# A change to a kernel

A Trainium2 kernel in raw Bass. Each change is traced through the code before it is run; then its result is given, and at the end why.

## The inputs

From the reference program:

~~~python
kernel_name = 'mk_adj_preln_d4_adj_128_d39bb3'
~~~

The reference program's inputs, by name, type and shape:

~~~text
x: float32 [8192, 128]
adj: float32 [8192, 8192]
L0_gnn_t: float32 [1]
L0_gnn_alpha: float32 [1]
L0_gnn_W: float32 [128, 128]
L0_gnn_b: float32 [128]
L1_gnn_W: float32 [128, 128]
L2_gnn_W: float32 [128, 128]
L2_gnn_b: float32 [128]
L3_gnn_W: float32 [128, 128]
L3_gnn_b: float32 [128]
~~~

## The kernel

This version passes the check below. Parts that the changes do not touch are left out, as marked.

~~~python
import concourse.bass as bass
from concourse import mybir
from contextlib import ExitStack
P = 128
TPG = 4
GROUP = TPG * P
PIECE = 512
SLOTS = 4
TOPK = 32
PREFIX = 64
NEAR = 4
ROUNDS_ALL = TOPK // 8
NEAR_OWN, NEAR_POOL = 3, 12
FAR_OWN, FAR_POOL = 6, 22
NEAR_CUTS = [5, 6, 8, NEAR_POOL]
FAR_CUTS = [12, 14, 17, FAR_POOL]
STRIDE = 8320
NAT = 4
CT = 4
SGG = 2
LN_EPS = 1e-5
fp32 = mybir.dt.float32
u32 = mybir.dt.uint32
u16 = mybir.dt.uint16
i32 = mybir.dt.int32
ALU = mybir.AluOpType
ACT = mybir.ActivationFunctionType
AX = mybir.AxisListType
RMAX = bass.bass_isa.ReduceOp.max
FAR_BELOW = -3.0e38
NOT_HERE = -3.0e37
class Steps:
    def __init__(self, engine, semaphore, carrier):
        self.engine, self.semaphore, self.carrier = engine, semaphore, carrier
        self.base, self.turn, self.per, self.k = 0, None, 0, 0
    def value(self, k):
        return self.base + k if self.turn is None else self.turn * self.per + (self.base + k)
    def mark(self, instruction):
        instruction.then_inc(self.semaphore, 1)
        self.k += 1
        return self.k
    def settle(self, k=None, tell=None):
        self.engine.wait_ge(self.semaphore, self.value(self.k if k is None else k))
        if tell is not None:
            self.engine.sem_inc(tell, 1)
        elif self.turn is not None:
            self.engine.sem_inc(self.carrier, 1)
    def link(self, instruction, tell=None):
        self.mark(instruction)
        self.settle(tell=tell)
    def enter(self, turn, per):
        self.base, self.turn, self.per, self.k = self.base + self.k, turn, per, 0
    def leave(self, turns):
        assert self.k == self.per, (self.k, self.per)
        self.base, self.turn, self.k = self.base + turns * self.per, None, 0
def build(nc, x, adj, alpha, w0, b0, w1, w2, b2, w3, b3, out):
    N = x.shape[0]
    NT = N // P
    NG = NT // TPG
    NPC = N // PIECE
    BPP = PIECE // P
    NP = NT // 2
    K4 = NPC // SLOTS
    NSG = NG // SGG
    TSG = TPG * SGG
    SGW = GROUP * SGG
    CHUNKS = NT // CT
    ROW = P + 1
    SPANS = [(0, 3), (3, 6), (6, 8)]
    NEAR_GROUPS = [[], [0], [1, 2, 3], [4, 5, 6], [7, 8, 9], [10, 11, 12], [13, 14, 15], []]
    PREPS = [(0, 3), (3, 6), (6, 9), (9, 12), (12, 16)]
    UNIT_GAP = 12
    PAIRS = NG * NP
    NPIECES = NG * NPC
    NKEY = 3
    KROWS = 2
    GBG = 8
# ... lines 78 to 83 left out
    HEAD = PREFIX + 1
    table = nc.dram_tensor("h_table", (HEAD + N, P), fp32).ap()
    near_table = table[0:HEAD + NEAR * PIECE, :]
    table_v = table[HEAD:HEAD + N, :].rearrange("(t p) f -> p t f", p=P)
    turned = nc.dram_tensor("adj_turned", (NG, NP, P, 2 * GROUP), fp32).ap()
    turned_v = turned.rearrange("(s h) k p (b x) -> s k p b h x", h=SGG, b=2)
    ctx = ExitStack()
    with ctx:
        def sb(name, shape, dt=fp32):
            return ctx.enter_context(nc.sbuf_tensor(name, shape, dt))
        def pb(name, shape):
            return ctx.enter_context(nc.psum_tensor(name, shape, fp32))
        def sem(name):
            return ctx.enter_context(nc.semaphore(name))
        X = sb("X", [P, NT, P])
        HB = sb("HB", [P, NT, ROW])
        H = HB[:, :, 0:P]
        GR = sb("GR", [P, NT, ROW])
        G = GR[:, :, 0:P]
        AGG = H
        D = sb("D", [P, 9 * 1024])
        PIECES = sb("PIECES", [P, max(SLOTS * TPG * PIECE, N)])
        ATS = sb("ATS", [P, NAT, 2 * GROUP])
        AT = [ATS[:, i, :] for i in range(NAT)]
        HT = sb("HT", [P, 2, GROUP])
# ... lines 109 to 114 left out
        W = [sb(f"W{i}", [P, P]) for i in range(4)]
        bias = sb("bias", [P, 3, P])
        alph = sb("alph", [P, 2])
        IDXN = sb("IDXN", [P, NT, 1 + NEAR_OWN], u16)
        IDXF = sb("IDXF", [P, NT, FAR_OWN], u16)
        POOLN = sb("POOLN", [P, NG, NEAR_POOL], u16)
        POOLF = sb("POOLF", [P, NG, FAR_POOL], u16)
        idx_own = [sb(f"idx_own{i}", [P, TPG * FAR_OWN], u32) for i in range(2)]
        idx_pool = [sb(f"idx_pool{i}", [P, FAR_POOL], u32) for i in range(2)]
        aside = [0]
        def later(n):
            aside[0] += n
            assert aside[0] <= PIECE
            return iota[:, aside[0] - n:aside[0]]
        keep = [later(TPG * FAR_POOL).rearrange("p (r k) -> p r k", r=TPG) for _ in range(2)]
        over = later(5 * FAR_POOL).rearrange("p (a k) -> p a k", a=5)
        fidx_row = later(TOPK)
        OWNM = sb("OWNM", [P, NT])
        own4 = sb("own4", [P, TPG])
        RS = sb("RS", [P, NT])
        DEN = sb("DEN", [P, NT])
        FLAGS = sb("FLAGS", [P, 3, NG])
        CTL = sb("CTL", [1, 4, NT], i32)
        sm = sb("sm", [P, 14, NT])
        DINV = sb("DINV", [P, NT])
        R2 = sb("R2", [P, NT])
        RSP = sb("RSP", [P, NT])
        EPSR = sb("EPSR", [P, NT])
        s4 = sb("s4", [P, 14, TPG])
        f8 = sb("f8", [P, 8])
        fidx = sb("fidx", [P, TOPK], u32)
        pfxn = sb("pfxn", [HEAD, P])
        nothing = sb("nothing", [P, FAR_OWN])
        no_key = sb("no_key", [P, FAR_POOL])
        IDXG = sb("IDXG", [P, NT, TOPK], u16)
        idx_extra = sb("idx_extra", [P, TOPK], u32)
        tsc = sb("tsc", [P, 2, 6])
        eps_col = sb("eps_col", [P, 1])
        pieces = [PIECES[:, i * TPG * PIECE:(i + 1) * TPG * PIECE].rearrange("p (r x) -> p r x", r=TPG)
                  for i in range(SLOTS)]
        slot_v = [PIECES[:, i * 2 * SGW:(i + 1) * 2 * SGW].rearrange("p (b h x) -> p b h x", b=2, h=SGG)
                  for i in range(SLOTS)]
        wide = [PIECES[:, i * 2 * SGW:(i + 1) * 2 * SGW].rearrange("p (b x) -> p b x", b=2) for i in range(SLOTS)]
        SQ = D[:, 0:N].rearrange("p (t f) -> p t f", f=P)
        def slots(first, count):
            return D[:, first * P:(first + count) * P].rearrange("p (k f) -> p k f", f=P)
        OWN_N, OWN_F = TPG * (1 + NEAR_OWN), TPG * FAR_OWN
        near_own = [slots(i * OWN_N, OWN_N) for i in range(2)]
        near_pool = [slots(2 * OWN_N + i * NEAR_POOL, NEAR_POOL) for i in range(2)]
        near_kept = slots(2 * (OWN_N + NEAR_POOL), NEAR_POOL)
        far_own = [slots(i * OWN_F, OWN_F) for i in range(2)]
        far_pool = slots(2 * OWN_F, FAR_POOL)
        extra = slots(0, TOPK)
        pfx = D[:, 71 * P:72 * P].rearrange("p (k f) -> p k f", f=PREFIX)
        FLAGR = D[:, N:N + 3 * NG].rearrange("p (a t) -> p a t", t=NG)
        ctlf = D[0:1, N + 3 * NG:N + 7 * NG].rearrange("p (a t) -> p a t", t=NG)
        flat = ATS[:, :, :].rearrange("p i x -> p (i x)")
        GB = flat.rearrange("p (g r f) -> p g r f", r=TPG, f=P)
        Hc = [flat[:, i * CT * ROW:(i + 1) * CT * ROW].rearrange("p (t f) -> p t f", f=ROW) for i in range(2)]
        far_kept = flat[:, 2 * CT * ROW:2 * CT * ROW + FAR_POOL * P].rearrange("p (k f) -> p k f", f=P)
        gmax, pmax = agg4[:, 0, :], agg4[:, 1, :]
        xc = agg4[:, 2:4, :]
        CW = NPC * 8
        at = [0]
        def part(n):
            at[0] += n
            assert at[0] <= D.shape[1]
            return D[:, at[0] - n:at[0]]
        cand = [part(TPG * CW).rearrange("p (c r e) -> p c r e", r=TPG, e=8) for _ in range(2)]
        cbase = part(TPG * NPC)
        pos = part(TPG * CW).rearrange("p (c r e) -> p c r e", r=TPG, e=8)
        keys = part(TPG * CW).rearrange("p (c r e) -> p c r e", r=TPG, e=8)
        zero = part(TPG * PREFIX).rearrange("p (r k) -> p r k", r=TPG)
        zcum = part(TPG * PREFIX).rearrange("p (r k) -> p r k", r=TPG)
        ones = part(PREFIX)
        top = part(TPG * 16).rearrange("p (r k) -> p r k", r=TPG)
        topd = part(TPG * 16).rearrange("p (r k) -> p r k", r=TPG)
        taken = part(TPG * 16).rearrange("p (r k) -> p r k", r=TPG)
# ... lines 193 to 195 left out
        KEY = [part(TPG * PIECE).rearrange("p (r x) -> p r x", r=TPG) for _ in range(NKEY)]
# ... lines 197 to 203 left out
        def narrow(n):
            scratch[0] += n
            assert scratch[0] <= psY.shape[1]
            return psY[:, scratch[0] - n:scratch[0]]
        s4p = narrow(14 * TPG).rearrange("p (k r) -> p k r", r=TPG)
        e4p = narrow(2 * TPG).rearrange("p (k r) -> p k r", r=TPG)
# ... lines 210 to 212 left out
        def sum4(r):
            return (psA, psN)[r // 2][:, (r % 2) * ROW:(r % 2 + 1) * ROW]
        def sum4_rows(h):
            return (psA, psN)[h][:, 0:2 * ROW].rearrange("p (r f) -> p r f", f=ROW)
        junk_tile = junk_rows[:, :]
        banks = [[psT[i][:, 0:GROUP], psT[i][:, GROUP:2 * GROUP], (psA, psN)[i]] for i in range(2)]
        def acc(i, r):
            return banks[i][r // 3][:, (r % 3) * ROW:(r % 3 + 1) * ROW]
        def acc_rows(i, n):
            count = SPANS[n][1] - SPANS[n][0]
            return banks[i][n][:, 0:count * ROW].rearrange("p (r f) -> p r f", f=ROW)
        def opens(r):
            return any(r == first for first, _ in SPANS)
        def closes(r):
            return any(r == end - 1 for _, end in SPANS)
        s_load = sem("s_load")
        s_ident = sem("s_ident")
# ... lines 230 to 232 left out
        weights_transposed = sem("weights_transposed")
        carrier = {e: sem(f"carrier_{e}") for e in ("dve", "act", "pe", "sp", "pool")}
        dve_step = sem("dve_step")
        pick_step = sem("pick_step")
# ... lines 237 to 262 left out
        pair_stored = [sem(f"pair_stored{i}") for i in range(NAT)]
        piece_multiplied = sem("piece_multiplied")
        sg_copied = sem("sg_copied")
        squared = sem("squared")
        sums_squared = sem("sums_squared")
        h2_ready = sem("h2_ready")
        pj_turned = sem("pj_turned")
        pj_copied = sem("pj_copied")
        pj_out = sem("pj_out")
        pj_taken = sem("pj_taken")
        prefix_t = sem("prefix_t")
        prefix_scanned = sem("prefix_scanned")
        prefix_n = sem("prefix_n")
        prefix_ready = sem("prefix_ready")
        head_stored = sem("head_stored")
        table_stored = [sem(f"table_stored{s}") for s in range(NSG)]
        idx_staged = sem("idx_staged")
        near_gathered = [sem(f"near_gathered{i}") for i in range(2)]
        far_own_gathered = [sem(f"far_own_gathered{i}") for i in range(2)]
        far_pool_gathered = sem("far_pool_gathered")
        far_pool_free = sem("far_pool_free")
        pool_kept = sem("pool_kept")
        pool_reduced = sem("pool_reduced")
        merged = sem("merged")
        extra_constants = sem("extra_constants")
        extra_staged = sem("extra_staged")
        extra_gathered = [sem(f"extra_gathered{i}") for i in range(2)]
        extra_reduced = sem("extra_reduced")
        x_ready = sem("x_ready")
        rooted = sem("rooted")
        scaled = sem("scaled")
        tiles_made = sem("tiles_made")
        sums_added = sem("sums_added")
        out_scaled = sem("out_scaled")
        out_taken = sem("out_taken")
        x_done = sem("x_done")
        s_out = sem("s_out")
        block = ctx.enter_context(nc.Block())
        LOADS = 9 * 16
        HALF = [slice(0, NT // 2), slice(NT // 2, NT)]
        UNITS = NG
        STORED = 16 * (PAIRS // NAT)
        def pause(count):
            for _ in range(count):
                yield
        FULL_N = 16 * (OWN_N + NEAR_POOL)
        PIECES_L1 = NSG * NP
        def prep_rows(first, end):
            return sm[:, :, 0:(end - first) * TPG] if end == NG else smp[:, :, 0:(end - first) * TPG]
        def tiles_of(A, g):
            return A[:, bass.ds(g * TPG, TPG)]
        def loaded(q):
            return 16 * (NG * K4 + q // SLOTS + 1)
        @block.sync
        def _(sp):
            sp.dma_start(X[:, :, :], x_v).then_inc(s_load, 16)
            sp.dma_start(wnat[:, 0, :], w0).then_inc(s_load, 16)
            sp.dma_start(wnat[:, 1, :], w2).then_inc(s_load, 16)
            sp.dma_start(W[1][:, :], w1).then_inc(s_load, 16)
            sp.dma_start(W[3][:, :], w3).then_inc(s_load, 16)
            for n, b in enumerate((b0, b2, b3)):
                sp.dma_start(bias[:, n, :], b.partition_broadcast(P)).then_inc(s_load, 16)
            sp.dma_start(alph[:, 0:1], alpha.partition_broadcast(P)).then_inc(s_load, 16)
            def general_rows():
                sp.wait_ge(ctl_ready, 1)
                any_general = sp.value_load(CTL[0:1, 3, 0:1], min_val=0, max_val=1)
                with sp.If(any_general > 0):
                    with sp.Fori(0, NT) as t:
                        general = sp.value_load(CTL[0:1, 2, bass.ds(t, 1)], min_val=0, max_val=1)
                        sp.wait_ge(row_used, t + 1)
                        sp.sem_inc(carrier["sp"], 1)
                        with sp.If(general > 0):
                            sp.dma_start(D[:, 0:N], adj_rows[bass.ds(t, 1), :, :]).then_inc(row_loaded, 16)
                        with sp.Else():
                            sp.dma_start(D[0:16, 0:8], adj_rows[0, 0:16, 0:8]).then_inc(row_loaded, 16)
            def store_pairs(n):
                for K in (2 * n, 2 * n + 1):
                    sp.wait_ge(pair_copied, K + 1)
                    sp.dma_start(turned[K // NP, K % NP, :, :], AT[K % NAT]).then_inc(pair_stored[K % NAT], 16)
            for n in range(NPIECES):
                if n >= SLOTS:
                    store_pairs(n - SLOTS)
                    sp.wait_ge(pair_transposed, 2 * (n - SLOTS + 1))
                    sp.wait_ge(masked, 2 * (n - SLOTS + 1))
                    if (n - SLOTS) % NPC == 0:
                        sp.wait_ge(scanned, 2 * (n - SLOTS) + 1)
                sp.dma_start(pieces[n % SLOTS], adj_v[n // NPC, n % NPC, :, :, :]).then_inc(piece_loaded[n % SLOTS], 16)
            for n in range(NPIECES - SLOTS, NPIECES):
                store_pairs(n)
            def load_wide(q, s, k):
                sp.wait_ge(piece_multiplied, q + 1)
                sp.dma_start(slot_v[q % SLOTS], turned_v[s, k, :, :, :, :]).then_inc(piece_loaded[q % SLOTS], 16)
            sp.wait_ge(pair_transposed, PAIRS)
            sp.wait_ge(masked, 2 * NPIECES)
            for s in range(NSG):
                for i in range(NAT):
                    sp.wait_ge(pair_stored[i], STORED * (s + 1) // NSG)
                for k in range(NP):
                    load_wide(s * NP + k, s, k)
                if s == 0:
                    general_rows()
            for c in range(CHUNKS):
                for s in range(NSG):
                    for kk in range(2):
                        n = (c * NSG + s) * 2 + kk
                        load_wide(PIECES_L1 + n, s, 2 * c + kk)
            for k in range(2):
                sp.wait_ge(x_done, k + 1)
                sp.dma_start(out_v[:, HALF[k], :], X[:, HALF[k], :]).then_inc(s_out, 16)
            sp.wait_ge(s_out, 32)
        @block.gpsimd
        def _(pool):
# ... lines 375 to 382 left out
            pool.memset(nothing[:, :], float(PREFIX)).then_inc(extra_constants, 1)
            pool.memset(IDXG[:, :, :], PREFIX).then_inc(extra_constants, 1)
            pool.memset(no_key[:, :], 0.0).then_inc(extra_constants, 1)
            pool.wait_ge(extra_constants, 3)
            pool.memset(pfxn[PREFIX:HEAD, :], FAR_BELOW).then_inc(extra_constants, 1)
            pool.wait_ge(pass_ready, 1)
            pool.memset(ones, 1.0).then_inc(pick_constants, 1)
            pool.memset(taken, -7.0).then_inc(pick_constants, 1)
            pool.iota(row_base, [[STRIDE, TPG]], base=-PREFIX, channel_multiplier=0,
                      allow_small_or_imprecise_dtypes=True).then_inc(pick_constants, 1)
            pool.iota(cbase, [[PIECE, NPC], [STRIDE, TPG]], base=0, channel_multiplier=0,
                      allow_small_or_imprecise_dtypes=True).then_inc(pick_constants, 1)
            for n in range(NPIECES):
                for r in range(TPG):
                    key = KEY[n % NKEY][:, r, :]
                    if r % KROWS == 0:
                        pool.wait_ge(masked, 2 * n + r // KROWS + 1)
                    pool.tensor_tensor(key, key, iota[:, :], ALU.mult).then_inc(keyed, 1)
            pool.wait_ge(flags_ready, 1)
            pool.partition_all_reduce(FLAGR[:, :, :].rearrange("p a t -> p (a t)"),
                                      FLAGS[:, :, :].rearrange("p a t -> p (a t)"), P, RMAX)\
                .then_inc(flags_reduced, 1)
            def gather(slot, rows, index, done, inc):
                pool.indirect_dma_start(slot, None, rows, bass.IndirectOffsetOnAxis(ap=index, axis=0)).then_inc(done, inc)
            def pool_gathers(ring, rows, index, n, cuts, done):
                def leaf(count):
                    most = ring.shape[1]
                    for k in range(count):
                        share = most * (k + 1) // count - most * k // count
                        gather(ring[:, k, :], rows, index[:, k:k + 1], done, 16 * share)
                if len(cuts) == 1:
                    leaf(cuts[0])
                    return
                with pool.If(n < cuts[0] + 1):
                    leaf(cuts[0])
                with pool.Else():
                    pool_gathers(ring, rows, index, n, cuts[1:], done)
            pool.wait_ge(ctl_ready, 1)
            for s in range(SGG):
                pool.wait_ge(table_stored[s], 16)
            pool.wait_ge(head_stored, 16)
            with pool.Fori(0, NG // 2) as i:
                for par in range(2):
                    n = pool.value_load(CTL[0:1, 0, bass.ds(i * 2 + par, 1)], min_val=1, max_val=NEAR_POOL)
                    pool.wait_ge(idx_staged, i * 2 + (par + 1))
                    pool.sem_inc(carrier["pool"], 1)
                    for k in range(OWN_N):
                        gather(near_own[par][:, k, :], near_table, idx_own[par][:, k:k + 1], near_gathered[par], 16)
                    pool_gathers(near_pool[par], near_table, idx_pool[par], n, NEAR_CUTS, near_gathered[par])
            for s in range(SGG, NSG):
                pool.wait_ge(table_stored[s], 16)
            any_general = pool.value_load(CTL[0:1, 3, 0:1], min_val=0, max_val=1)
            with pool.If(any_general > 0):
                with pool.Fori(0, NT) as t:
                    pool.wait_ge(extra_staged, t + 1)
                    pool.sem_inc(carrier["pool"], 1)
                    for k in range(TOPK):
                        gather(extra[:, k, :], table, idx_extra[:, k:k + 1], extra_gathered[k % 2], 16)
                    for i in range(2):
                        pool.wait_ge(extra_gathered[i], t * (8 * TOPK) + 8 * TOPK)
                        pool.sem_inc(carrier["pool"], 1)
                pool.wait_ge(extra_reduced, NT)
            with pool.Fori(0, NG // 2) as i:
                for par in range(2):
                    n = pool.value_load(CTL[0:1, 1, bass.ds(i * 2 + par, 1)], min_val=1, max_val=FAR_POOL)
                    pool.wait_ge(idx_staged, i * 2 + (NG + par + 1))
                    pool.sem_inc(carrier["pool"], 1)
                    for k in range(OWN_F):
                        gather(far_own[par][:, k, :], table, idx_own[par][:, k:k + 1], far_own_gathered[par], 16)
                    pool.wait_ge(far_pool_free, i * 2 + (par + 1))
                    pool.sem_inc(carrier["pool"], 1)
                    pool_gathers(far_pool, table, idx_pool[par], n, FAR_CUTS, far_pool_gathered)
        @block.tensor
        def _(pe):
            pe.wait_ge(s_load, LOADS)
            pe.wait_ge(ident_ready, 3)
            nc.tensor.transpose(psX[:, 0:P], wnat[:, 0, :], ident[:, :])
            nc.tensor.transpose(psX[:, P:2 * P], wnat[:, 1, :], ident[:, :]).then_inc(weights_transposed, 1)
            def project(n, w):
                with pe.Fori(0, NG // 2) as i:
                    for h in range(2):
                        pe.wait_ge(staged, i * 2 + (n * NG + h + 1))
                        for r in range(TPG):
                            last = nc.tensor.transpose(psT[h][:, r * P:(r + 1) * P],
                                                       AT[h][:, r * P:(r + 1) * P], ident[:, :])
                        last.then_inc(stage_read, 1)
                    for h, ps in enumerate((psX, psY)):
                        pe.wait_ge(hT_copied, i * 2 + (n * NG + h + 1))
                        pe.wait_ge(proj_out, i * 2 + (n * NG + h + 1))
                        for r in range(TPG):
                            last = nc.tensor.matmul(ps[:, r * P:(r + 1) * P],
                                                    AT[h][:, GROUP + r * P:GROUP + (r + 1) * P], W[w][:, :],
                                                    start=True, stop=True)
                        last.then_inc(projected, 1)
            def turn_pair(K):
                n, h = K // 2, K % 2
                if h == 0:
                    pe.wait_ge(piece_loaded[n % SLOTS], 16 * (n // SLOTS + 1))
                if K >= 2:
                    pe.wait_ge(pair_copied, K - 1)
                for b in range(2):
                    x0 = h * 2 * P + b * P
                    for r in range(TPG):
                        last = nc.tensor.transpose(psT[h][:, b * GROUP + r * P:b * GROUP + (r + 1) * P],
                                                   pieces[n % SLOTS][:, r, x0:x0 + P], ident[:, :])
                last.then_inc(pair_transposed, 1)
            def add_pair(K):
                g, k = K // NP, K % NP
                pe.wait_ge(pair_copied, K + 1)
                if g and k == 0:
                    pe.wait_ge(agg_copied, g)
                for b in range(2):
                    j = 2 * k + b
                    for r in range(TPG):
                        last = nc.tensor.matmul(sum4(r), AT[K % NAT][:, b * GROUP + r * P:b * GROUP + (r + 1) * P],
                                                HB[:, j, :], start=(j == 0 and r % 2 == 0),
                                                stop=(j == NT - 1 and r % 2 == 1))
                last.then_inc(pair_used, 1)
            def turn_h1(u, b):
                pe.wait_ge(h1_ready, b + 1)
                if u and b < len(PREPS) - 1:
                    pe.wait_ge(pj_taken, u)
                elif u:
                    pe.wait_ge(pj_copied, u)
                for r in range(TPG):
                    last = nc.tensor.transpose(psX[:, r * P:(r + 1) * P], G[:, u * TPG + r, :], ident[:, :])
                last.then_inc(pj_turned, 1)
            def project_h1(u, b):
                pe.wait_ge(pj_copied, u + 1)
                if u:
                    pe.wait_ge(pj_taken, u)
                for r in range(TPG):
                    last = nc.tensor.matmul((psX if b < len(PREPS) - 1 else psY)[:, r * P:(r + 1) * P], HT[:, u % 2, r * P:(r + 1) * P], W[1][:, :],
                                            start=True, stop=True)
                last.then_inc(pj_out, 1)
# ... lines 518 to 531 left out
            def turn_h2(u):
                pe.wait_ge(h2_ready, u + 1)
                pe.wait_ge(pj_copied, UNITS + u)
                for r in range(TPG):
                    last = nc.tensor.transpose(psX[:, r * P:(r + 1) * P], AGG[:, u * TPG + r, :], ident[:, :])
                last.then_inc(pj_turned, 1)
            def project_h2(u):
                pe.wait_ge(pj_copied, UNITS + u + 1)
                pe.wait_ge(pj_taken, UNITS + u)
                if u == SGG:
                    pe.wait_ge(prefix_ready, 1)
                for r in range(TPG):
                    last = nc.tensor.matmul(psY[:, r * P:(r + 1) * P], HT[:, u % 2, r * P:(r + 1) * P], W[2][:, :],
                                            start=True, stop=True)
                last.then_inc(pj_out, 1)
            def turn_prefix():
                pe.wait_ge(pj_taken, UNITS + 1)
                pe.wait_ge(pj_copied, UNITS + SGG)
                nc.tensor.transpose(psX[:, 0:PREFIX], AGG[0:PREFIX, 0, :], ident[0:PREFIX, 0:PREFIX])\
                    .then_inc(prefix_t, 1)
            def turn_prefix_back():
                pe.wait_ge(pj_taken, UNITS + SGG)
                pe.wait_ge(prefix_scanned, 1)
                nc.tensor.transpose(psY[0:PREFIX, P:2 * P], pfx[:, 1, :], ident[:, :]).then_inc(prefix_n, 1)
            def turned_pass():
                pe.wait_ge(pair_copied, PAIRS)
                pe.wait_ge(agg_copied, NG)
                for s in range(NSG):
                    for k in range(NP):
# ... lines 561 to 575 left out
                        if s == 0:
                            first, end = PREPS[-1]
                            for u in range(first, end):
                                if k == 9 + 2 * (u - first):
                                    turn_h1(u, len(PREPS) - 1)
                                if k == 10 + 2 * (u - first):
                                    project_h1(u, len(PREPS) - 1)
                        if s:
                            k0 = 20 if s <= 2 else 24
# ... lines 585 to 641 left out
        def _(act):
            st = Steps(act, act_step, carrier["act"])
            asked = [0]
            def wait_job():
                asked[0] += 1
                act.wait_ge(for_act, asked[0])
            def job(out, in_, func, **kw):
                wait_job()
                nc.scalar.activation(out, in_, func, **kw).then_inc(from_act, 1)
            def project(n):
                with act.Fori(0, NG // 2) as i:
                    for h in range(2):
                        act.wait_ge(stage_read, i * 2 + (n * NG + h + 1 + 2))
                        act.wait_ge(projected, i * 2 + (n * NG + h + 1))
                        act.sem_inc(carrier["act"], 1)
                        nc.scalar.activation(AT[h][:, GROUP:2 * GROUP], psT[h][:, 0:GROUP], ACT.Copy)\
                            .then_inc(hT_copied, 1)
            def copy_pair(K):
                act.wait_ge(pair_transposed, K + 1)
                if K >= NAT:
                    act.wait_ge(pair_used, K - NAT + 1)
                    act.wait_ge(pair_stored[K % NAT], 16 * (K // NAT))
                nc.scalar.activation(AT[K % NAT], psT[K % 2][:, :], ACT.Copy).then_inc(pair_copied, 1)
            def mask(K):
                n, rows = K // 2, slice(K % 2 * KROWS, (K % 2 + 1) * KROWS)
                act.wait_ge(piece_loaded[n % SLOTS], 16 * (n // SLOTS + 1))
                if n >= NKEY:
                    act.wait_ge(scanned, K - 2 * NKEY + 1)
                nc.scalar.activation(KEY[n % NKEY][:, rows, :], pieces[n % SLOTS][:, rows, :], ACT.Sign)\
                    .then_inc(masked, 1)
            def copy_sums(g):
                act.wait_ge(pair_used, (g + 1) * NP)
                if g:
                    act.wait_ge(x_updated, g)
                for h in range(2):
                    t = g * TPG + 2 * h
                    nc.scalar.activation(RS[:, t:t + 2], sum4_rows(h)[:, :, P], ACT.Copy)
                    last = nc.scalar.activation(agg4[:, 2 * h:2 * h + 2, :], sum4_rows(h)[:, :, 0:P], ACT.Copy,
                                                scale=alph[:, 0:1])
                last.then_inc(agg_copied, 1)
# ... lines 682 to 684 left out
                def square(row, t):
                    st.mark(nc.scalar.activation(junk_tile, G[:, t, :], ACT.Square, accum_out=sm[:, row, t:t + 1]))
                    st.settle()
# ... lines 688 to 741 left out
            def squares_of(A, row, tiles):
                for t in tiles:
                    st.mark(nc.scalar.activation(junk_tile, A[:, t, :], ACT.Square, accum_out=sm[:, row, t:t + 1]))
                    st.settle()
            def take_sums(s):
                act.wait_ge(piece_multiplied, SLOTS + (s + 1) * NP)
                for r in range(TSG):
                    t = s * TSG + r
                    st.mark(nc.scalar.activation(junk_tile, acc(s % 2, r)[:, 0:P], ACT.Square,
                                                 accum_out=sm[:, 2, t:t + 1]))
                    st.settle()
                for n, (first, end) in enumerate(SPANS):
                    ts = slice(s * TSG + first, s * TSG + end)
                    nc.scalar.activation(DEN[:, ts], acc_rows(s % 2, n)[:, :, P], ACT.Copy)
                    last = nc.scalar.activation(AGG[:, ts, :], acc_rows(s % 2, n)[:, :, 0:P], ACT.Copy)
                last.then_inc(sg_copied, 1)
            def l1_rows(s):
# ... lines 759 to 792 left out
                if first == 0:
# ... lines 794 to 798 left out
                    act.wait_ge(extra_constants, 4)
                    nc.scalar.dma_start(table[0:HEAD, :], pfxn[:, :]).then_inc(head_stored, 16)
            def l3_tile(t):
                c, par = t // CT, t % 2
# ... lines 803 to 825 left out
            def squares(A):
                for k in range(2):
                    job(SQ[:, HALF[k], :], A[:, HALF[k], :], ACT.Square)
            def layernorm():
                squares(H)
                job(sm[:, 1, :], sm[:, 0, :], ACT.Sqrt)
# ... lines 832 to 854 left out
            def clip_rows(u):
                act.wait_ge(out_taken, u + 1)
                tiles = range(u * TPG, (u + 1) * TPG)
                st.mark(nc.scalar.activation(AGG[:, u * TPG:(u + 1) * TPG, :], AGG[:, u * TPG:(u + 1) * TPG, :],
                                             ACT.Relu))
                st.settle()
                squares_of(AGG, 2, tiles)
# ... lines 862 to 873 left out
        def _(dve):
            v = nc.vector
            st = Steps(dve, dve_step, carrier["dve"])
            link, mark, settle = st.link, st.mark, st.settle
            asked = [0]
            def S(k, ts=slice(0, NT)):
                return sm[:, k, ts]
            def tell_act(n=1):
                asked[0] += n
                dve.sem_inc(for_act, n)
            def answered():
                dve.wait_ge(from_act, asked[0])
            def ask():
                tell_act()
                answered()
            def by_row(a, n=NT):
                return a.unsqueeze(2).to_broadcast([P, n, P])
            def by_feature(n):
                return bias[:, n, :].unsqueeze(1).to_broadcast([P, NT, P])
            def group_bias(n):
                return bias[:, n, :].unsqueeze(1).to_broadcast([P, TPG, P])
            def layernorm():
                link(v.tensor_reduce(S(0), X[:, :, :], AX.X, ALU.add))
                link(v.tensor_scalar(S(0), S(0), -1.0 / P, None, ALU.mult))
                link(v.tensor_tensor(H[:, :, :], X[:, :, :], by_row(S(0)), ALU.add))
                squares(0)
                link(v.tensor_scalar(S(0), S(0), 1.0 / P, LN_EPS, ALU.mult, ALU.add))
                ask()
                link(v.reciprocal(S(1), S(1)))
                link(v.scalar_tensor_tensor(H[:, :, :], H[:, :, :], 0.0, by_row(S(1)), ALU.max, ALU.mult))
            def squares(k):
                first = asked[0]
                tell_act(2)
                for n, half in enumerate(HALF):
                    dve.wait_ge(from_act, first + n + 1)
                    mark(v.tensor_reduce(sm[:, k, half], SQ[:, half, :], AX.X, ALU.add))
                settle()
            def artanh_asks(y, ts=slice(0, NT)):
                a, q = S(12, ts), S(11, ts)
                link(v.tensor_scalar(q, y, -1.0, 1.0, ALU.mult, ALU.add))
                link(v.reciprocal(q, q))
                link(v.scalar_tensor_tensor(a, y, 1.0, q, ALU.add, ALU.mult))
                tell_act()
            def artanh_ends(out, y, ts=slice(0, NT)):
                q, y2, m = S(11, ts), S(10, ts), S(9, ts)
                link(v.tensor_tensor(y2, y, y, ALU.mult))
                link(v.tensor_scalar(q, y2, 1.0 / 13, None, ALU.mult))
                for k in (11, 9, 7, 5, 3):
                    link(v.scalar_tensor_tensor(q, q, 1.0 / k, y2, ALU.add, ALU.mult))
                link(v.scalar_tensor_tensor(q, q, 1.0, y, ALU.add, ALU.mult))
                link(v.tensor_scalar(m, y, 0.25, None, ALU.is_lt))
                answered()
                link(v.scalar_tensor_tensor(q, S(13, ts), -0.5, q, ALU.mult, ALU.add))
                link(v.tensor_tensor(q, q, m, ALU.mult))
                link(v.scalar_tensor_tensor(out, S(13, ts), 0.5, q, ALU.mult, ALU.add))
            def artanh(out, y):
                artanh_asks(y)
                artanh_ends(out, y)
            def project(n, src, dest):
                def stage(i, h):
                    dve.wait_ge(stage_read, i * 2 + (n * NG + h + 1))
                    dve.sem_inc(carrier["dve"], 1)
                    v.tensor_copy(AT[h][:, 0:GROUP], tiles_of(src, i * 2 + h)).then_inc(staged, 1)
                def take(i, h, g):
                    dve.wait_ge(projected, i * 2 + (n * NG + h + 1 + 2))
                    dve.sem_inc(carrier["dve"], 1)
                    ps = (psX, psY)[h][:, :].rearrange("p (r f) -> p r f", f=P)
                    v.tensor_copy(g, ps).then_inc(proj_out, 1)
# ... lines 942 to 951 left out
            def small_of(g):
                return s4p if g < NG - 1 else s4
            def pick(g):
                found = cand[g % 2]
# ... lines 956 to 992 left out
                for part_of, to, _ in parts:
# ... lines 994 to 996 left out
                    yield
                for part_of, to, count in parts:
                    pk.mark(v.tensor_copy(taken[:, :, to:to + count], top[:, :, to:to + count]))
                pk.settle()
                for part_of, to, _ in parts:
# ... lines 1002 to 1005 left out
                for pool_of, left, rounds in ((pooln, kn, 2), (poolf, kfar, 3)):
                    for rd in range(rounds):
# ... lines 1008 to 1010 left out
                        yield
                pk.mark(v.tensor_copy(POOLN[:, g, :], pooln[:, 0:NEAR_POOL]))
                pk.mark(v.tensor_copy(POOLF[:, g, :], poolf[:, 0:FAR_POOL]))
                pk.mark(v.tensor_reduce(s4[:, 9, :], pos[:, near, :, :].rearrange("p c r e -> p r c e"), AX.XY, ALU.add))
                pk.mark(v.tensor_reduce(sp[:, 8, :], pos[:, far, :, :].rearrange("p c r e -> p r c e"), AX.XY, ALU.add))
# ... lines 1016 to 1040 left out
                yield
                pk.mark(v.scalar_tensor_tensor(sp[:, 9, 0:1], FLAGS[:, 0, g:g + 1], NEAR_POOL + 0.5, sp[:, 9, 0:1],
                                               ALU.is_gt, ALU.max))
                pk.mark(v.scalar_tensor_tensor(topd, top, 0.0, topd, ALU.is_gt, ALU.mult))
                pk.settle()
                yield
                pk.mark(v.scalar_tensor_tensor(FLAGS[:, 2, g:g + 1], FLAGS[:, 1, g:g + 1], FAR_POOL + 0.5, sp[:, 9, 0:1],
                                               ALU.is_gt, ALU.max))
                for into, (_, to, count) in zip((IDXN[:, ts, 1:], IDXF[:, ts, :]), parts):
                    pk.mark(v.tensor_tensor(into, topd[:, :, to:to + count],
                                            sp[:, 3, :].unsqueeze(2).to_broadcast([P, TPG, count]), ALU.add))
                pk.settle()
            def update(g):
# ... lines 1054 to 1070 left out
            def prepare(first, end):
                ts = slice(first * TPG, end * TPG)
                n = (end - first) * TPG
                rows = prep_rows(first, end)
                def T(k):
                    return rows[:, k, :]
                def U(k):
                    return sm[:, k, ts]
                yield from pause(5)
                link(v.tensor_reduce(T(0), X[:, ts, :], AX.X, ALU.add))
# ... lines 1081 to 1102 left out
                y, ys, q, y2, m = T(5), U(1), T(11), U(10), U(9)
                link(v.tensor_scalar(rows[:, 2:4, :], sm[:, 7:9, ts], 1e-15, None, ALU.max))
                mark(v.tensor_scalar(ys, T(2), 1.0 - 1e-5, None, ALU.min))
                link(v.tensor_scalar(y, T(2), 1.0 - 1e-5, None, ALU.min))
# ... lines 1107 to 1180 left out
            def general_form():
                STEPS = 3 * ROUNDS_ALL + 7
                any_general = dve.value_load(CTL[0:1, 3, 0:1], min_val=0, max_val=1)
                with dve.If(any_general > 0):
                    ge = Steps(dve, general_step, carrier["dve"])
                    with dve.Fori(0, NG) as g:
                        ge.enter(g, STEPS * TPG)
                        for r in range(TPG):
                            t = bass.ds(g * TPG + r, 1)
                            general = dve.value_load(CTL[0:1, 2, t], min_val=0, max_val=1)
                            dve.wait_ge(row_loaded, g * (16 * TPG) + 16 * (r + 1))
                            dve.sem_inc(carrier["dve"], 1)
                            with dve.If(general > 0):
                                row = D[:, 0:N]
# ... lines 1195 to 1211 left out
            def stage_list(q):
# ... lines 1213 to 1235 left out
                settle(tell=idx_staged)
            def pool_max(out, ring, kept, mask, n, cuts, done):
                def leaf(count):
                    if done:
                        dve.wait_ge(pool_reduced, done)
                    v.tensor_tensor(kept[:, 0:count, :], ring[:, 0:count, :],
                                    mask[:, 0:count].unsqueeze(2).to_broadcast([P, count, P]), ALU.add).then_inc(pool_kept, 1)
                    dve.wait_ge(pool_kept, done + 1)
                    v.tensor_reduce(out, kept[:, 0:count, :].rearrange("p k f -> p f k"), AX.X, ALU.max)\
                        .then_inc(pool_reduced, 1)
# ... lines 1246 to 1252 left out
            def near_group(g):
                par, base = g % 2, GB[:, g % GBG, :, :]
                n = dve.value_load(CTL[0:1, 0, g:g + 1], min_val=1, max_val=NEAR_POOL)
                dve.wait_ge(near_gathered[par], FULL_N * (g // 2 + 1))
                if g == 0:
                    for i in range(NAT):
# ... lines 1259 to 1269 left out
            def merge_base(g):
                dve.wait_ge(table_stored[g // SGG], 16)
                if g == 0:
                    dve.wait_ge(head_stored, 16)
                for r in range(TPG):
                    t = g * TPG + r
                    mark(v.scalar_tensor_tensor(AGG[:, t, :], AGG[:, t, :], OWNM[:, t:t + 1], GB[:, g % GBG, r, :],
                                                ALU.add, ALU.max))
                settle()
# ... lines 1279 to 1294 left out
            def far_tile(t):
# ... lines 1296 to 1300 left out
                if r == 0:
                    dve.wait_ge(far_own_gathered[par], 16 * OWN_F * (g // 2 + 1))
                dve.sem_inc(carrier["dve"], 1)
                link(v.tensor_reduce(gmax, far_own[par][:, r * FAR_OWN:(r + 1) * FAR_OWN, :].rearrange("p k f -> p f k"),
                                     AX.X, ALU.max))
                link(v.tensor_tensor(gmax, gmax, AGG[:, t, :], ALU.max))
                if r == 0:
                    dve.wait_ge(far_pool_gathered, 16 * FAR_POOL * (g + 1))
                    dve.sem_inc(carrier["dve"], 1)
                pool_max(pmax, far_pool, far_kept, keep[par][:, r, :], n, FAR_CUTS, NT + t)
# ... lines 1311 to 1317 left out
            def invert_root(t):
                par = t % 2
                dve.wait_ge(rooted, t + 1)
                v.reciprocal(tsc[:, par, 4:5], tsc[:, par, 3:4]).then_inc(scaled, 1)
# ... lines 1322 to 1325 left out
                def T(k):
                    return S(k, ts)
# ... lines 1328 to 1406 left out
            def turned_pass():
                near_done, merged_to = 0, 0
                for s in range(NSG):
                    for _ in l1_rows(s):
                        pass
                    for g in NEAR_GROUPS[s]:
                        near_group(g)
                        near_done = g + 1
                    while merged_to < near_done and merged_to // SGG <= s:
                        merge_base(merged_to)
                        merged_to += 1
            def add_sums(c, s):
                m = c * NSG + s
                dve.wait_ge(piece_multiplied, SLOTS + PIECES_L1 + 2 * (m + 1))
                if c:
                    dve.wait_ge(sums_added, m - NSG + 1)
                for n, (first, end) in enumerate(SPANS):
                    sums = GR[:, s * TSG + first:s * TSG + end, :]
                    if c == 0:
                        last = v.tensor_copy(sums, acc_rows(m % 2, n))
                    else:
                        last = v.tensor_tensor(sums, acc_rows(m % 2, n), sums, ALU.add)
                last.then_inc(sums_added, 1)
# ... lines 1430 to 1513 left out
_INS = ["x", "adj", "L0_gnn_alpha", "L0_gnn_W", "L0_gnn_b", "L1_gnn_W", "L2_gnn_W", "L2_gnn_b", "L3_gnn_W",
        "L3_gnn_b"]
def kernel(**inputs):
# ... lines 1517 to 1521 left out
    for name in _INS:
        a = np.ascontiguousarray(inputs[name])
        arrays[f"in_{name}"] = a
        args.append(nc.dram_tensor(f"in_{name}", a.shape, mybir.dt.from_np(a.dtype), kind="ExternalInput").ap())
    out = nc.dram_tensor("out_x", inputs["x"].shape, mybir.dt.float32, kind="ExternalOutput").ap()
# ... lines 1527 to 1530 left out
~~~

## The check

Each version is built for the chip and then run in the instruction-level simulator with its race detector on. The run must end, and the outputs must be finite and agree with the reference within bounds. A version can fail by a data race, a semaphore race, a deadlock, NaN or inf, wrong values, a read of memory that it has not written, or a refusal by the build. The simulator fills memory that was never written with NaN and refuses most reads of bytes that still belong to an earlier tile.

## Change 1, to the kernel above

~~~diff
--- before.py
+++ after.py
@@ -15,6 +15,7 @@
 NEAR_CUTS = [5, 6, 8, NEAR_POOL]
 FAR_CUTS = [12, 14, 17, FAR_POOL]
 STRIDE = 8320
+BURST = 5
 NAT = 4
 CT = 4
 SGG = 2
@@ -22,6 +23,7 @@
 fp32 = mybir.dt.float32
 u32 = mybir.dt.uint32
 u16 = mybir.dt.uint16
+u8 = mybir.dt.uint8
 i32 = mybir.dt.int32
 ALU = mybir.AluOpType
 ACT = mybir.ActivationFunctionType
@@ -165,6 +167,7 @@
         far_own = [slots(i * OWN_F, OWN_F) for i in range(2)]
         far_pool = slots(2 * OWN_F, FAR_POOL)
         extra = slots(0, TOPK)
+        idle = [D[:, k * P:(k + 1) * P].bitcast(u8) for k in (70, 71)]
         pfx = D[:, 71 * P:72 * P].rearrange("p (k f) -> p k f", f=PREFIX)
         FLAGR = D[:, N:N + 3 * NG].rearrange("p (a t) -> p a t", t=NG)
         ctlf = D[0:1, N + 3 * NG:N + 7 * NG].rearrange("p (a t) -> p a t", t=NG)
@@ -284,6 +287,7 @@
         pool_kept = sem("pool_kept")
         pool_reduced = sem("pool_reduced")
         merged = sem("merged")
+        rested = sem("rested")
         extra_constants = sem("extra_constants")
         extra_staged = sem("extra_staged")
         extra_gathered = [sem(f"extra_gathered{i}") for i in range(2)]
@@ -404,19 +408,37 @@
                 .then_inc(flags_reduced, 1)
             def gather(slot, rows, index, done, inc):
                 pool.indirect_dma_start(slot, None, rows, bass.IndirectOffsetOnAxis(ap=index, axis=0)).then_inc(done, inc)
-            def pool_gathers(ring, rows, index, n, cuts, done):
+            def rests(first, last):
+                return len([k for k in range(first, last) if k % BURST == 0])
+            def rest(so_far, held):
+                pool.wait_ge(rested, so_far + (2 * rests(0, held) + 2))
+                pool.sem_inc(carrier["pool"], 1)
+                for area in idle:
+                    pool.memset(area, 0).then_inc(rested, 1)
+            def own_gathers(ring, rows, index, done, so_far):
+                for k in range(ring.shape[1]):
+                    if k % BURST == 0:
+                        rest(so_far, k)
+                    gather(ring[:, k, :], rows, index[:, k:k + 1], done, 16)
+            def pool_gathers(ring, rows, index, n, cuts, done, so_far, held):
                 def leaf(count):
                     most = ring.shape[1]
                     for k in range(count):
+                        if (held + k) % BURST == 0:
+                            rest(so_far, held + k)
                         share = most * (k + 1) // count - most * k // count
                         gather(ring[:, k, :], rows, index[:, k:k + 1], done, 16 * share)
+                    if rests(held + count, held + most):
+                        pool.sem_inc(rested, 2 * rests(held + count, held + most))
                 if len(cuts) == 1:
                     leaf(cuts[0])
                     return
                 with pool.If(n < cuts[0] + 1):
                     leaf(cuts[0])
                 with pool.Else():
-                    pool_gathers(ring, rows, index, n, cuts[1:], done)
+                    pool_gathers(ring, rows, index, n, cuts[1:], done, so_far, held)
+            RESTS_N, RESTS_F = rests(0, OWN_N + NEAR_POOL), rests(0, OWN_F + FAR_POOL)
+            pool.sem_inc(rested, 2)
             pool.wait_ge(ctl_ready, 1)
             for s in range(SGG):
                 pool.wait_ge(table_stored[s], 16)
@@ -426,9 +448,10 @@
                     n = pool.value_load(CTL[0:1, 0, bass.ds(i * 2 + par, 1)], min_val=1, max_val=NEAR_POOL)
                     pool.wait_ge(idx_staged, i * 2 + (par + 1))
                     pool.sem_inc(carrier["pool"], 1)
-                    for k in range(OWN_N):
-                        gather(near_own[par][:, k, :], near_table, idx_own[par][:, k:k + 1], near_gathered[par], 16)
-                    pool_gathers(near_pool[par], near_table, idx_pool[par], n, NEAR_CUTS, near_gathered[par])
+                    so_far = i * (4 * RESTS_N) + 2 * par * RESTS_N
+                    own_gathers(near_own[par], near_table, idx_own[par], near_gathered[par], so_far)
+                    pool_gathers(near_pool[par], near_table, idx_pool[par], n, NEAR_CUTS, near_gathered[par],
+                                 so_far, OWN_N)
             for s in range(SGG, NSG):
                 pool.wait_ge(table_stored[s], 16)
             any_general = pool.value_load(CTL[0:1, 3, 0:1], min_val=0, max_val=1)
@@ -447,11 +470,11 @@
                     n = pool.value_load(CTL[0:1, 1, bass.ds(i * 2 + par, 1)], min_val=1, max_val=FAR_POOL)
                     pool.wait_ge(idx_staged, i * 2 + (NG + par + 1))
                     pool.sem_inc(carrier["pool"], 1)
-                    for k in range(OWN_F):
-                        gather(far_own[par][:, k, :], table, idx_own[par][:, k:k + 1], far_own_gathered[par], 16)
+                    so_far = i * (4 * RESTS_F) + (2 * par * RESTS_F + 2 * NG * RESTS_N)
+                    own_gathers(far_own[par], table, idx_own[par], far_own_gathered[par], so_far)
                     pool.wait_ge(far_pool_free, i * 2 + (par + 1))
                     pool.sem_inc(carrier["pool"], 1)
-                    pool_gathers(far_pool, table, idx_pool[par], n, FAR_CUTS, far_pool_gathered)
+                    pool_gathers(far_pool, table, idx_pool[par], n, FAR_CUTS, far_pool_gathered, so_far, OWN_F)
         @block.tensor
         def _(pe):
             pe.wait_ge(s_load, LOADS)
~~~

### Trace

**1. The hunks in order.**
- `BURST = 5` and `u8` are new names.
- `idle` is two uint8 views of D, columns 70·128..71·128 and 71·128..72·128.
- `rested` is a new semaphore.
- `rests`, `rest` and `own_gathers` are new. `pool_gathers` gains `so_far, held`, inner rests and a closing `sem_inc`.
- `pool.sem_inc(rested, 2)` is added before the `ctl_ready` wait.
- The near and far loops compute `so_far`, and their own gathers go through `own_gathers`. Gather slots, index columns and increments keep their values.

**2. Sizes.** PREPS ends at 16 and `prep_rows` compares `end == NG`, so NG = 16, NT = 64, N = 8192, NPC = 16. OWN_N = 4·4 = 16 and OWN_F = 4·6 = 24. D has 9216 columns, which is 72 slots of 128. Each idle area is 128 fp32 = 512 bytes per partition, and the second ends at column 9216, exactly the end of D. No memory is allocated.

**3. Do the idle slots meet a gather ring?** Near: `near_own` takes slots 0..31, `near_pool` 32..55, `near_kept` 56..67. Far: `far_own` takes 0..47 and `far_pool = slots(2 * OWN_F, FAR_POOL)` takes 48..69. `extra` takes 0..31. The general row `D[:, 0:N]` takes 0..63. FLAGR and `ctlf` lie in columns 8192..8303, slot 64. Slots 70 and 71 are outside all of them. The far pool ends one slot below the first idle area, so an area at slot 69 would have collided; this one does not.

**4. `pfx` is slot 71. Can a memset destroy the prefix?** `turn_prefix_back` reads `pfx[:, 1, :]` after `prefix_scanned` and increments `prefix_n`. The rows end in `pfxn`, which `nc.scalar.dma_start(table[0:HEAD, :], pfxn[:, :]).then_inc(head_stored, 16)` stores. The Pool queue runs `pool.wait_ge(head_stored, 16)` before the near loop, hence before any rest. The scan's writes and the transpose's read lie upstream of that full count of 16. The copy from `psY` to `pfxn` is partly left out, but `head_stored` cannot carry correct rows without the transpose having completed.

**5. Picking scratch.** The printed parts are cand 1024, cbase 64, pos 512, keys 512, zero and zcum 512, ones 64, and top, topd, taken 192, giving 2880. KEY adds 3·2048 = 6144, reaching 9024 plus the unprinted parts. KEY[2] therefore can reach slot 70 (8960..9087). Its users are `masked` on ScalarE, the Pool multiply, then the VectorE scan. `flags_ready` follows the final FLAGS writes of `pick`, Pool waits for it, and later waits `ctl_ready`. The Pool multiply only runs after `masked`. The scan feeds the candidates from which the last flags are made. The first idle memset is behind both waits, so KEY is finished. Parts of `pick` are left out; no printed line touches KEY after the flags.

**6. Near semaphore arithmetic.** Seed: rested = 2. Group 0 has `so_far` = 0. At k = 0 the wait is 0 + 0 + 2 = 2, met by the seed; two memsets bring 4. At k = 5, `rests(0,5)` = 1, wait 4. At k = 10 wait 6; at k = 15 wait 8, after which the count is 10.
In the pool part `held` = 16, so 16 + k is a multiple of 5 at 20 and 25. `rests(0,20)` = 4 gives wait 10, then 12. With 12 gathers, 25 gives wait 12, then 14.
RESTS_N = |{0,5,10,15,20,25}| = 6, so group 1 has `so_far` = 12 and first waits 14. It matches.

**7. The shorter near leaves.** Leaf 5 covers 16..20 and does one rest; `rests(21, 28)` = 1 adds 2. Leaf 6 covers 16..21, and `rests(22,28)` = 1. Leaf 8 covers 16..23, and `rests(24,28)` = 1. Leaf 12 has `rests(28,28)` = 0 and skips the increment. Every branch contributes 12 per group. Middle trip i = 4, par = 1: `so_far` = 96 + 12 = 108, first wait 110 = 2 + 9·12. Last, i = 7, par = 1: 168 + 12 = 180, first wait 182, ending at 194.

**8. Far arithmetic.** The offset `2 * NG * RESTS_N` = 192, so the first far wait is 194. Own rests are at 0, 5, 10, 15, 20, and pool rests at 25, 30, 35, 40, 45, so RESTS_F = 10, 20 counts a group.
Leaf 12 covers 24..35 (3 rests), with `rests(36,46)` = 2 adding 4. Leaf 14 covers 24..37 (3 rests) with 2 left. Leaf 17 covers 24..40 (4 rests) with 1 left. Leaf 22 does all 5. Group 1 starts at 20 + 192 + 2 = 214 = 194 + 20. Last trip: i = 7 gives 280 + 20 + 192 = 492, first wait 494, final count 514. The general block between the loops does not touch `rested`.

**9. Can a different set of increments meet a wait?** Each wait value equals the total of everything issued before it on the Pool queue. A leaf's `sem_inc` may land before the preceding memsets complete, since the sequencer does not wait for engine completion. With leaf 5 of group 0 the count could go 10 → 12 by `sem_inc` while two memsets are open, but the next wait is 14 and needs both. No later increment is issued before that wait passes, as all increments come from this one queue. No early pass exists, and no wait exceeds its total.

**10. Memset over memset.** Both areas are rewritten at each rest. `pool.wait_ge(rested, ...)` demands the earlier pair's completion increments, and the two areas are disjoint. The GPSIMD page in the Trainium skill warns that consecutive Pool instructions are not a barrier between cores; here the same bytes are also separated by a semaphore.

**11. Could the extra wait block progress?** It depends only on Pool's own prior memsets and `sem_inc`s, so no other engine enters a cycle. VectorE may hold the shared port for an instruction, which is delay only. The `far_pool_free` wait keeps its place between own and pool gathers.

**12. Operand legality.** The target is SBUF, all 128 partitions, uint8, value 0, contiguous 512 elements; GpSimd supports memset on SBUF. No PSUM is touched. The bytes are never read as data, so their zeros alter no value.

**13. Register waits inside `pool.If` / `Else`.** `rest` in a leaf evaluates `so_far` plus a constant inside a branch. Each wait is followed by `pool.sem_inc(carrier["pool"], 1)`, the same form as other register-valued waits. `so_far` derives from the loop register i, live in both branches. Whether an expression computed in one branch could be reused in the other is builder behaviour that no printed line shows, so it stays a residual doubt.

**14. Later users of slots 70 and 71.** `SQ` ends at column N and `far_kept` lies in `ATS`. The final memsets have no waiter and no printed later access to the area. Parts of `l3_tile`, `general_form` and `merge_extra` are left out.

**15. Weighing.** The counts close on every branch, and the rings are disjoint from the idle slots. The riskiest new access is the memset of slot 71 over `pfx`, closed by `pool.wait_ge(head_stored, 16)`. The remaining doubt is the register expression within branches and the unprinted users of D. The forecast is a pass.

Verdict before the run: it passes the check (chance of passing: 82 in 100).

### Result

The version passed the check.

## Why change 1 passed

A near version was refused by the build:

~~~text
AssertionError: ran out of SBUF while allocating tensor idle (dt.uint8[128, 2048]); need 2048B, have 464B (base=228880, top=229344)
  line 1540, in kernel: build(nc, *args, out)
  line 154, in build: idle = sb("idle", [P, 2048], u8)
  line 95, in sb: return ctx.enter_context(nc.sbuf_tensor(name, shape, dt))
~~~

From that version to this one (the hunks that bear on the fault; 4 others are left out):

~~~diff
--- before.py
+++ after.py
@@ -152,5 +152,4 @@
         idx_extra = sb("idx_extra", [P, TOPK], u32)
         tsc = sb("tsc", [P, 2, 6])
-        idle = sb("idle", [P, 2048], u8)
         eps_col = sb("eps_col", [P, 1])
         pieces = [PIECES[:, i * TPG * PIECE:(i + 1) * TPG * PIECE].rearrange("p (r x) -> p r x", r=TPG)
@@ -169,4 +168,5 @@
         far_pool = slots(2 * OWN_F, FAR_POOL)
         extra = slots(0, TOPK)
+        idle = [D[:, k * P:(k + 1) * P].bitcast(u8) for k in (70, 71)]
         pfx = D[:, 71 * P:72 * P].rearrange("p (k f) -> p k f", f=PREFIX)
         FLAGR = D[:, N:N + 3 * NG].rearrange("p (a t) -> p a t", t=NG)
~~~

The scratch for the new memsets is a view of D: `idle = [D[:, k * P:(k + 1) * P].bitcast(u8) for k in (70, 71)]`. It costs no SBUF. The near version asked for its own tensor, `sb("idle", [P, 2048], u8)`, and the build refused it: "need 2048B, have 464B". The message gives the deciding rule, that a new allocation must fit what is left. Of the two hunks shown, the first removes that request and the second puts the view of D in its place.

Reusing D moves the risk to aliasing. `far_pool = slots(2 * OWN_F, FAR_POOL)` ends at slot 69, and near data ends at 67. `pfx` is slot 71, but its rows are stored through `pfxn` before Pool passes `pool.wait_ge(head_stored, 16)`. KEY[2] may reach slot 70; it is picking scratch, and Pool has waited on `flags_ready` and `ctl_ready` by the first rest.

Each area is rewritten at every rest, so `rest` waits for everything added before it, the seed of 2 included. The closing `sem_inc` keeps each branch at 12 per near group and 20 per far group, so the far loop opens at 194 and the count ends at 514. The build stopped the near version before any simulation, and its other differing hunks are not printed, so the two versions say nothing about the waits.

On a chip. No chip run of this version is shown, and a pass in the simulator leaves that open.

The trace in hindsight. The forecast was right. Step 2 decided the space question with "No memory is allocated"; steps 3 to 5 closed the aliasing and steps 6 to 10 the counts. Recounted: RESTS_N 6, RESTS_F 10, first waits 182 and 494 in the last groups, totals 194 and 514. Step 4 rested on a left-out copy into `pfxn`, step 5 on left-out parts of `pick` and unprinted allocations in D, step 14 on left-out parts of `l3_tile`, `general_form` and `merge_extra`. The pass settles, for the simulated run, the doubts of steps 13 and 14 about register expressions in branches and later users of slots 70 and 71; branches that the test's inputs did not take are not run.

To carry over. When dummy writes are placed in an alias of a nearly full SBUF, check that the view adds no allocation, list every other view of those columns with the wait that ends its use, and total the semaphore over every branch, since register-based wait values assume equal totals.
